# A change to a kernel

A Trainium2 kernel in raw Bass. Each change is traced through the code before it is run; then its result is given, and at the end why.

## The inputs

From the reference program:

~~~python
kernel_name = 'mk_adaln_ffn_d1_seqx_r4_936328'
_drawn_inputs = setup_inputs
def setup_inputs(seed: int=0):
    np.random.seed(seed)
    _w = jnp.asarray
    def _rec_inputs():
        import jax
        import jax.numpy as jnp
        _rk = jax.random.key(seed)
        x = -1.394e-06 + 0.9999 * jax.random.normal(jax.random.fold_in(_rk, 1), (16, 256, 512), jnp.float32)
        _lenS = 256 - jax.random.randint(jax.random.fold_in(_rk, 7), (16,), 0, max(1, 256 // 4) + 1, jnp.int32)
        _lenS2 = 256 - jax.random.randint(jax.random.fold_in(_rk, 8), (16,), 0, max(1, 256 // 4) + 1, jnp.int32)
        cond_2048 = -0.00499425 + 1.0058 * jax.random.normal(jax.random.fold_in(_rk, 11), (16, 512), jnp.float32)
        return (x, cond_2048)
    x, cond_2048 = _rec_inputs()
    def _L0_cond_setup():
        import jax, jax.numpy as jnp
        import numpy as np
        B, T, D = (16, 128, 512)
        key = jax.random.key(seed)
        k0, k1, k2, k3 = jax.random.split(key, 4)
        scale = 1.0 / np.sqrt(D)
        return {'initial_state': jax.random.normal(k0, (B, D), jnp.float32), 'inputs': jax.random.normal(k1, (B, T, D), jnp.float32), 'W_ih': jax.random.normal(k2, (D, 3 * D), jnp.float32) * scale, 'W_hh': jax.random.normal(k3, (D, 3 * D), jnp.float32) * scale, 'b_ih': jnp.zeros((3 * D,), jnp.float32), 'b_hh': jnp.zeros((3 * D,), jnp.float32)}
    _L0_cond_all = _L0_cond_setup()
    _L0_cond_in = {k: v for k, v in _L0_cond_all.items() if k in ('W_ih', 'W_hh', 'b_ih', 'b_hh')}
    del _L0_cond_all
    def _L0_ffn_setup():
        import jax, jax.numpy as jnp
        import numpy as np
        TOP_K = 2
        key = jax.random.key(seed)
        ks = jax.random.split(key, 5)
        B, T, D, E, H = (4, 512, 512, 8, 352)
        s = 1.0 / np.sqrt(D)
        sh = 1.0 / np.sqrt(H)
        return {'x': jax.random.normal(ks[0], (B, T, D), dtype=jnp.float32), 'Wg': jax.random.normal(ks[1], (E, D), dtype=jnp.float32) * s, 'W1': jax.random.normal(ks[2], (E, H, D), dtype=jnp.float32) * s, 'W2': jax.random.normal(ks[3], (E, H, D), dtype=jnp.float32) * s, 'W3': jax.random.normal(ks[4], (E, D, H), dtype=jnp.float32) * sh}
    _L0_ffn_all = _L0_ffn_setup()
    _L0_ffn_in = {k: v for k, v in _L0_ffn_all.items() if k in ('Wg', 'W1', 'W2', 'W3')}
    del _L0_ffn_all
    return {'x': x, 'cond_2048': cond_2048, 'L0_cond_W_ih': _L0_cond_in['W_ih'], 'L0_cond_W_hh': _L0_cond_in['W_hh'], 'L0_cond_b_ih': _L0_cond_in['b_ih'], 'L0_cond_b_hh': _L0_cond_in['b_hh'], 'L0_ffn_Wg': _L0_ffn_in['Wg'], 'L0_ffn_W1': _L0_ffn_in['W1'], 'L0_ffn_W2': _L0_ffn_in['W2'], 'L0_ffn_W3': _L0_ffn_in['W3']}
def setup_inputs(seed=0):
    import zlib
    import numpy as np
    out = dict(_drawn_inputs(seed))
    spreads = {'L0_cond_b_ih': (0.0, 0.1), 'L0_cond_b_hh': (0.0, 0.323)}
    factors = {'cond_2048': 3.616}
    for name, (base, spread) in spreads.items():
        noise = np.random.default_rng([zlib.crc32(name.encode()), seed]).standard_normal(out[name].shape)
        drawn = base * np.exp(spread * noise) if base else spread * noise
        out[name] = jnp.asarray(drawn.astype(out[name].dtype))
    for name, factor in factors.items():
        out[name] = (out[name] * factor).astype(out[name].dtype)
    return out
~~~

## The kernel

This version passes the check below. Parts that the changes do not touch are left out, as marked.

~~~python
from contextlib import ExitStack
import concourse.bass as bass
from concourse import mybir
F32 = mybir.dt.float32
F32R = mybir.dt.float32r
F16 = mybir.dt.float16
I32 = mybir.dt.int32
U32 = mybir.dt.uint32
ALU = mybir.AluOpType
ACT = mybir.ActivationFunctionType
AX_X = mybir.AxisListType.X
AX_XY = mybir.AxisListType.XY
RMAX = bass.bass_isa.ReduceOp.max
P = 128
def gru_moe_kernel(nc, x_feat, x_tok, h0_feat, w_hh, b_feat, w_gate, w_units, w_inproj, out):
    CHUNKS, _, K, TOK = x_feat.shape
    B = h0_feat.shape[2]
    D = K * P
# ... lines 19 to 46 stand in the diff
    FFN_OPS = 4
    with ExitStack() as ctx:
        def sb(name, shape, dt=F32):
            return ctx.enter_context(nc.sbuf_tensor(name, shape, dt))
        def ps(name, shape):
            return ctx.enter_context(nc.psum_tensor(name, shape, F32))
        def sem(name):
            return ctx.enter_context(nc.semaphore(name))
        ident = sb("ident", [P, P])
        iota_e = sb("iota_e", [P, E])
        zeros_r = sb("zeros_r", [P, P], F32R)
        whh = sb("whh", [P, 2, K, M * P], F16)
        bias = sb("bias", [P, 2, M])
        gi_bias = sb("gi_bias", [P, M])
        bhn = sb("bhn", [P, K, B])
        wg_raw = sb("wg_raw", [P, K, E])
        wg = sb("wg", [P, K, P], F32R)
# ... lines 64 to 66 left out
        h_now = sb("h_now", [P, 2, K, B])
        h_parts = sb("h_parts", [P, K, 2, B], F16)
        h_log = sb("h_log", [P, K, TOK])
        rz1 = sb("rz1", [P, 2 * K, B])
        rz = sb("rz", [P, 2 * K, B])
        rzs = sb("rzs", [P, 2 * K, B])
        hn1 = sb("hn1", [P, K, B])
        hn = sb("hn", [P, K, B])
        rh = sb("rh", [P, K, B])
        npre = sb("npre", [P, K, B])
        nt = sb("nt", [P, K, B])
        zh = sb("zh", [P, K, B])
        omz = sb("omz", [P, K, B])
        nmix = sb("nmix", [P, K, B])
        x_raw = sb("x_raw", [P, K, TOK])
        x_split = sb("x_split", [P, 2, K, TOK], F32R)
        wi_split = sb("wi_split", [P, 2, UCOLS], F32R)
        gi = sb("gi", [P, 2, M, TOK])
# ... lines 85 to 91 stand in the diff
        hid_split = sb("hid_split", [P, 2, 2, TOK], F32R)
        scT = sb("scT", [2 * E, TOK])
        score = sb("score", [P, TT, E])
        score1 = sb("score1", [P, TT, E])
        top = sb("top", [P, TT, 8])
        top_i = sb("top_i", [P, TT, 8], U32)
        top_f = sb("top_f", [P, TT, 8])
        gap = sb("gap", [P, TT])
        prob = sb("prob", [P, 2, TT])
        w_1 = sb("w_1", [P, TT, E])
        w_2 = sb("w_2", [P, TT, E])
        w_te = sb("w_te", [P, TT, E])
        wT = sb("wT", [E, TOK])
        w_exp = sb("w_exp", [P, 2, TOK])
        y_sb = sb("y_sb", [P, TT, D])
        w_dram = nc.dram_tensor("w_scratch", [E, TOK], F32, kind="Internal").ap()
        y_ps = ps("y_ps", [P, TT, 512])
        a_ps = ps("a_ps", [P, 512])
# ... lines 110 to 115 stand in the diff
        mag_ready = sem("mag_ready")
        gh_ready = sem("gh_ready")
        gru_ops = sem("gru_ops")
        sig_rz = sem("sig_rz")
        tanh_n = sem("tanh_n")
        x_loaded = sem("x_loaded")
        x_hi = sem("x_hi")
        x_lo = sem("x_lo")
        wi_loaded = sem("wi_loaded")
        wi_hi = sem("wi_hi")
        wi_lo = sem("wi_lo")
        gi_mm = sem("gi_mm")
        gi_ready = sem("gi_ready")
        wu_loaded = sem("wu_loaded")
        wu_hi = sem("wu_hi")
        wu_lo = sem("wu_lo")
        wu_used = sem("wu_used")
        a_mm = sem("a_mm")
        b_mm = sem("b_mm")
        sig_a = sem("sig_a")
        ffn_ops = sem("ffn_ops")
        hid_hi = sem("hid_hi")
        f_hi = sem("f_hi")
        f_lo = sem("f_lo")
        score_mm = sem("score_mm")
        route_ops = sem("route_ops")
        score_T = sem("score_T")
        probs = sem("probs")
        w_T = sem("w_T")
        wT_out = sem("wT_out")
        w_loaded = [sem("w_even_loaded"), sem("w_odd_loaded")]
        y_read = sem("y_read")
        xres_loaded = sem("xres_loaded")
        stored = sem("stored")
# ... lines 150 to 165 stand in the diff
                group(CHUNKS - 1, g, True, False, True)
            finish(CHUNKS - 1)
            start(CHUNKS, False, True)
            with eng.Fori(0, GROUPS) as g:
                group(CHUNKS, g, False, False, True)
            finish(CHUNKS)
        def step_no(c, g, s):
# ... lines 173 to 183 stand in the diff
                eng.wait_ge(const_ready, 2)
            else:
                nc.vector.memset(spare[:], 0.0)
        block = ctx.enter_context(nc.Block())
        @block.sync
        def _(sp):
            sp.dma_start(whh_raw[:], w_hh).then_inc(loaded, 16)
# ... lines 191 to 226 stand in the diff
            pool.wait_ge(const_ready, 1)
            nc.gpsimd.affine_select(out=ident[:], in_=ident[:], compare_op=ALU.not_equal, fill=1.0,
                                    base=0, pattern=[[-1, P]], channel_multiplier=1
                                    ).then_inc(const_ready, 1)
            pool.wait_ge(const_ready, 2)
            pool.wait_ge(setup, 3)
            nc.gpsimd.partition_all_reduce(mags[:, 4:5], mags[:, 2:3], P, RMAX).then_inc(mag_ready, 1)
            nc.gpsimd.partition_all_reduce(mags[:, 5:6], mags[:, 3:4], P, RMAX).then_inc(mag_ready, 1)
            for f in range(CHUNKS):
                if f:
                    pool.wait_ge(stored, 16 * f)
                pool.dma_start(y_sb[:], x_tok[bass.ds(f * TOK, TOK), :].rearrange(
                    "(t p) d -> p t d", p=P)).then_inc(xres_loaded, 16)
                pool.wait_ge(route_ops, N_ROUTE * (f + 1))
                if f:
                    for e in range(2):
                        pool.wait_ge(w_loaded[e], 16 * (E // 2) * f)
# ... lines 244 to 306 stand in the diff
                            nc.scalar.activation(sig[:], a_ps[:], ACT.Sigmoid, scale=scale(SC_IH)
                                                 ).then_inc(sig_a, 1)
                            if i + 1 < UG:
                                split_wu(c, g, i + 1)
# ... lines 311 to 321 stand in the diff
            def chain(ins):
                done[0] += 1
                ins.then_inc(setup, 1)
# ... lines 325 to 330 stand in the diff
            chain(V.tensor_scalar(mags[:, 3:4], mags[:, 3:4], 1.0, None, ALU.max))
            dve.wait_ge(mag_ready, 2)
            chain(V.tensor_scalar(mags[:, 4:6], mags[:, 4:6], 2.0 ** -40, None, ALU.max))
            chain(V.tensor_scalar(sc[:, SC_PW:SC_PH + 1].bitcast(I32), mags[:, 4:6].bitcast(I32),
                                  0x7F800000, None, ALU.bitwise_and))
            chain(V.tensor_scalar(sc[:, SC_W:SC_H + 1].bitcast(I32), sc[:, SC_PW:SC_PH + 1].bitcast(I32),
                                  -1.0, float((127 + 14 + 127) << 23), ALU.mult, ALU.add))
            chain(V.tensor_scalar(sc[:, SC_IH:SC_IH + 1], scale(SC_PH), 2.0 ** -14, None, ALU.mult))
            chain(V.tensor_scalar(sc[:, SC_INV:SC_INV + 1], scale(SC_PW), 2.0 ** -14, scale(SC_IH),
                                  ALU.mult, ALU.mult))
            chain(V.tensor_scalar(sc[:, SC_NH:SC_NH + 1], scale(SC_H), -1.0, None, ALU.mult))
            chain(V.tensor_scalar(whh[:, 0], whh_raw[:], scale(SC_W), None, ALU.mult))
            chain(V.scalar_tensor_tensor(out=whh[:, 1], in0=whh_raw[:], scalar=scale(SC_W),
                                         in1=whh[:, 0], op0=ALU.mult, op1=ALU.subtract))
            chain(V.tensor_scalar(h_now[:, 0], h_now[:, 1], scale(SC_H), None, ALU.mult))
            chain(V.tensor_copy(h_parts[:, :, 0], h_now[:, 0]))
            chain(V.tensor_tensor(h_parts[:, :, 1], h_now[:, 0], h_parts[:, :, 0], ALU.subtract))
            chain(V.tensor_copy(gi_bias[:], bias[:, 0]))
            chain(V.tensor_tensor(gi_bias[:, 0:2 * K], bias[:, 0, 0:2 * K], bias[:, 1, 0:2 * K], ALU.add))
            chain(V.tensor_copy(bhn[:], bias[:, 1, 2 * K:M].unsqueeze(2).to_broadcast([P, K, B])))
            chain(V.memset(zeros_r[:].bitcast(F32), 0.0))
            for k in range(K):
                V.tensor_copy(wg[:, k], zeros_r[:].bitcast(F32))
            for e in range(E):
                chain(V.memset(iota_e[:, e:e + 1], float(e)))
# ... lines 356 to 375 stand in the diff
                    ins.then_inc(route_ops, 1)
                    n[0] += 1
# ... lines 378 to 386 stand in the diff
                settle(nc.vector)
                for t in range(TT):
                    op(V.max(top[:, t], score[:, t]), t == TT - 1)
                settle(nc.vector)
                for t in range(TT):
# ... lines 392 to 397 stand in the diff
                                       ALU.is_equal, ALU.mult), False)
                for t in range(TT):
                    op(V.tensor_scalar(w_2[:, t], iota_e[:], top_f[:, t, 1:2], prob[:, 1, t:t + 1],
                                       ALU.is_equal, ALU.mult), t == TT - 1)
# ... lines 402 to 419 stand in the diff
                at = g * (GS * B) + s * B
# ... lines 421 to 431 stand in the diff
                after(RZ_A)
                op(V.scalar_tensor_tensor(out=rz[:], in0=gh_ps[:, 0:2 * K, 1, :], scalar=inv,
                                          in1=rz1[:], op0=ALU.mult, op1=ALU.add))
                op(V.scalar_tensor_tensor(out=hn1[:], in0=gh_ps[:, 2 * K:M, 0, :], scalar=inv,
                                          in1=bhn[:], op0=ALU.mult, op1=ALU.add))
                after(HN_A)
                op(V.scalar_tensor_tensor(out=hn[:], in0=gh_ps[:, 2 * K:M, 1, :], scalar=inv,
                                          in1=hn1[:], op0=ALU.mult, op1=ALU.add))
                after(HN_B)
                dve.wait_ge(sig_rz, t + 1)
                op(V.tensor_tensor(rh[:], rzs[:, 0:K], hn[:], ALU.mult))
                after(R_HN)
                op(V.tensor_tensor(npre[:], rh[:], gi_c[:, 2 * K:M], ALU.add))
                op(V.tensor_tensor(zh[:], rzs[:, K:2 * K], h_now[:, now], ALU.mult))
                op(V.tensor_scalar(omz[:], rzs[:, K:2 * K], scale(SC_NH), scale(SC_H), ALU.mult, ALU.add))
                after(ONE_Z)
                dve.wait_ge(tanh_n, t + 1)
                op(V.tensor_tensor(nmix[:], nt[:], omz[:], ALU.mult))
                after(N_MIX)
                op(V.tensor_tensor(h_now[:, new], nmix[:], zh[:], ALU.add))
                after(H_NEW)
                op(V.tensor_copy(h_parts[:, :, 0], h_now[:, new]))
                after(H_HI)
# ... lines 455 to 490 stand in the diff
                                            ).then_inc(ffn_ops, 1)
            def finish(c):
                f = c - 1
                dve.wait_ge(wu_used, SPLITS + UNITS * (f + 1))
# ... lines 495 to 509 stand in the diff
                            mm = pe.matmul(gh_ps[:, m].rearrange("p a b -> p (a b)"),
                                           whh[:, part, k, m * P:(m + 1) * P],
# ... lines 512 to 533 stand in the diff
                for i, (a, b) in enumerate(PARTS):
                    for k in range(K):
                        mm = pe.matmul(dst[:], wu_split[:, u % SPLITS, a, col + k * P:col + (k + 1) * P],
                                       f_split[:, b, k], start=(i == 0 and k == 0),
                                       stop=(i == 2 and k == K - 1))
                mm.then_inc(signal, 1)
            def down(c, g, u):
                n = unit_no(c, g, u)
                pe.wait_ge(ffn_ops, FFN_OPS * (n + 1) + HID_LO)
                for t in range(TT):
                    for a, b in PARTS:
                        mm = pe.matmul(y_ps[:, t], hid_split[:, u % 2, a, t * P:(t + 1) * P],
# ... lines 546 to 582 stand in the diff
                            up(c, g, i, b_ps, W2, b_mm)
                        elif kind == "Y" and ffn:
# ... lines 585 to 591 stand in the diff
    import concourse.bacc as bacc
    from concourse import mybir as mb
    from concourse.bass_utils import run_bass_kernel_spmd
    x = np.asarray(x)
# ... lines 596 to 620 stand in the diff
        "x_feat": x_feat,
        "x_tok": x_tok,
        "h0_feat": feat(np.asarray(cond_2048).T),
        "w_hh": feat(np.asarray(L0_cond_W_hh)),
        "b_feat": b_feat,
        "w_gate": feat(np.asarray(L0_ffn_Wg).T),
# ... lines 627 to 633 stand in the diff
    gru_moe_kernel(nc, *args, y)
    r = run_bass_kernel_spmd(nc, [{f"in_{n}": a for n, a in arrays.items()}], core_ids=[0])
    return np.ascontiguousarray(r.results[0]["out_y"].reshape(T, B, D).transpose(1, 0, 2))
~~~

## The check

Each version is built for the chip and then run in the instruction-level simulator with its race detector on. The run must end, and the outputs must be finite and agree with the reference within bounds. A version can fail by a data race, a semaphore race, a deadlock, NaN or inf, wrong values, a read of memory that it has not written, or a refusal by the build. The simulator fills memory that was never written with NaN and refuses most reads of bytes that still belong to an earlier tile.

## Change 1, to the kernel above

~~~diff
--- before.py
+++ after.py
@@ -19,28 +19,35 @@
     M = 3 * K
     E = w_gate.shape[2]
     UNITS = w_units.shape[0]
-    PER_E = UNITS // E
-    GROUPS = w_inproj.shape[0]
+    GROUPS = 2
     STEPS = TOK // B
     GS = STEPS // GROUPS
     UG = UNITS // GROUPS
-    MG = M // GROUPS
+    EG = E // GROUPS
+    HE = UNITS * P // E
+    WI = w_inproj.shape[0]
+    MW = M // WI
+    assert WI == 2 + GROUPS and UG * P == EG * HE
     TT = TOK // P
     W1, W2, W3 = 0, K * P, 2 * K * P
     UCOLS = 3 * K * P
     SPLITS = 3
-    assert UG % SPLITS == 0 and UG % 2 == 0 and MG * K * P == UCOLS
-    BLOCKS = [
-        [("A", 0), ("B", 0), ("G", 0)],
-        [("A", 1), ("B", 1), ("Y", 0)],
-        [("A", 2), ("B", 2)],
-        [("Y", 1), ("A", 3), ("B", 3)],
-        [("G", 1), ("Y", 2), ("A", 4)],
-        [("B", 4), ("Y", 3)],
-        [("A", 5), ("B", 5), ("Y", 4)],
-        [("G", 2), ("Y", 5)],
-    ]
-    assert GS == len(BLOCKS)
+    assert MW * K * P == UCOLS and UG % 2 == 1 and EG % 2 == 0
+    order = []
+    for u in range(UG):
+        order += [("A", u), ("B", u)] + [("Y", u - 1)] * (u > 0)
+        order += [("G", (u - 3) // 3)] * (u in (3, 6))
+    order += [("G", MW - 1), ("Y", UG - 1)]
+    BLOCKS = [order[len(order) * s // GS:len(order) * (s + 1) // GS] for s in range(GS)]
+    def experts_of(u):
+        rows = []
+        for e in range(u * P // HE, ((u + 1) * P - 1) // HE + 1):
+            r0, r1 = max(0, e * HE - u * P), min(P, (e + 1) * HE - u * P)
+            if r0 == 32 and r1 > 64:
+                rows.append((e, r0, 64))
+                r0 = 64
+            rows.append((e, r0, r1))
+        return rows
     (RZ_A, RZ_B, HN_A, HN_B, R_HN, N_PRE, Z_H, ONE_Z, N_MIX, H_NEW, H_HI, H_LO, H_LOG) = range(1, 14)
     GRU_OPS = 13
     (SILU, GATED, WEIGHTED, HID_LO) = range(1, 5)
@@ -85,7 +92,7 @@
         assert M * TOK == K * M * P
         whh_raw = gi[:, 1].rearrange("p a b -> p (a b)").rearrange("p (k m) -> p k m", k=K)
         f_split = sb("f_split", [P, 2, K, TOK], F32R)
-        w_raw = sb("w_raw", [P, UCOLS])
+        w_raw = sb("w_raw", [P, 2, UCOLS])
         wu_split = sb("wu_split", [P, SPLITS, 2, UCOLS], F32R)
         sig = sb("sig", [P, TOK])
         hid = sb("hid", [P, TOK])
@@ -110,6 +117,7 @@
         b_ps = ps("b_ps", [P, 512])
         gh_ps = ps("gh_ps", [P, M, 2, B])
         misc_ps = ps("misc_ps", [P, 512])
+        GI_BANKS = (misc_ps, b_ps, misc_ps)
         loaded = sem("loaded")
         const_ready = sem("const_ready")
         setup = sem("setup")
@@ -150,16 +158,21 @@
         SC_W, SC_H, SC_INV, SC_IH, SC_NH, SC_PW, SC_PH = range(7)
         def scale(i):
             return sc[:, i:i + 1]
-        def walk(eng, start, group, finish):
+        def walk(eng, prep, start, group, finish):
+            prep(0, False)
+            start(-1, True, False)
             with eng.Fori(0, GROUPS) as g:
                 group(-1, g, False, True, False)
+            prep(1, False)
             start(0, True, False)
             with eng.Fori(0, GROUPS) as g:
                 group(0, g, True, True, False)
+            prep(2, False)
             with eng.Fori(1, CHUNKS - 1) as c:
                 start(c, True, True)
                 with eng.Fori(0, GROUPS) as g:
                     group(c, g, True, True, True)
+                prep(c + 2, True)
                 finish(c)
             start(CHUNKS - 1, False, True)
             with eng.Fori(0, GROUPS) as g:
@@ -173,11 +186,15 @@
             return c * STEPS + g * GS + s
         def unit_no(c, g, u):
             return (c - 1) * UNITS + g * UG + u
-        def piece_no(c, g, j):
-            return (c + 1) * M + g * MG + j
-        def group_no(c, g):
-            return (c + 1) * GROUPS + g
+        def wi_no(c, p):
+            return (c + 1) * WI + p
+        def gate_no(c, p, j):
+            return (c + 1) * M + p * MW + j
+        CREDIT = 1
+        def prev_in_ring(n, u):
+            return n - SPLITS if u >= SPLITS else n - u - (UG - u) % SPLITS - ((UG - u) % SPLITS == 0) * SPLITS
         N_ROUTE = 6 + 2 * TT + 3 * TT
+        GAP = 5 + 2 * TT
         N_SETUP = 20 + E
         def settle(eng):
             if eng is nc.sync:
@@ -191,36 +208,38 @@
             sp.dma_start(h_now[:, 1], h0_feat).then_inc(loaded, 16)
             sp.dma_start(bias[:], b_feat).then_inc(loaded, 16)
             sp.dma_start(wg_raw[:], w_gate).then_inc(loaded, 16)
-            def load_x(n):
+            def prep(n, ffn):
                 settle(nc.sync)
-                sp.wait_ge(x_lo, n)
-                sp.dma_start(x_raw[:], x_feat[bass.ds(n, 1)].rearrange("o p k t -> (o p) k t")
+                sp.wait_ge(x_lo, n + CREDIT)
+                sp.dma_start(x_raw[:], x_feat[bass.ds(n % CHUNKS, 1)].rearrange("o p k t -> (o p) k t")
                              ).then_inc(x_loaded, 16)
+                load_wi(wi_no(n - 1, 0), 0, 0, wi_no(n - 1, 0), (n - 2) * UNITS - 1 if ffn else None)
+            def load_wi(w, row, slot, wi_split_no, units):
+                settle(nc.sync)
+                sp.wait_ge(wi_lo, wi_split_no + CREDIT)
+                if units is not None:
+                    settle(nc.sync)
+                    sp.wait_ge(wu_lo, units + 1 + CREDIT)
+                sp.dma_start(w_raw[:, slot], w_inproj[bass.ds(row, 1)].rearrange("o p n -> (o p) n")
+                             ).then_inc(wi_loaded, 16)
             def start(c, proj, ffn):
                 if proj:
-                    load_x(c + 1)
+                    load_wi(wi_no(c, 1), 1, 1, wi_no(c, 0), unit_no(c, 0, 0) if ffn else None)
             def group(c, g, rec, proj, ffn):
                 if proj:
-                    settle(nc.sync)
-                    sp.wait_ge(wi_lo, group_no(c, g))
-                    if ffn:
-                        settle(nc.sync)
-                        sp.wait_ge(wu_lo, unit_no(c, g, 0))
-                    sp.dma_start(w_raw[:], w_inproj[bass.ds(g, 1)].rearrange("o p n -> (o p) n")
-                                 ).then_inc(wi_loaded, 16)
+                    load_wi(wi_no(c, 2 + g), 2 + g, 0, wi_no(c, 1 + g), unit_no(c, g, 0) - 1 if ffn else None)
                 if ffn:
                     for u in range(UG):
                         n = unit_no(c, g, u)
                         settle(nc.sync)
-                        sp.wait_ge(wu_lo, n)
-                        if proj and u == 0:
+                        sp.wait_ge(wu_lo, n + (u == 0) + CREDIT)
+                        if proj and u < 2:
                             settle(nc.sync)
-                            sp.wait_ge(wi_lo, group_no(c, g) + 1)
-                        sp.dma_start(w_raw[:],
+                            sp.wait_ge(wi_lo, wi_no(c, 2 + g) + u + CREDIT)
+                        sp.dma_start(w_raw[:, (u + 1) % 2],
                                      w_units[bass.ds(g * UG + u, 1)].rearrange("o p n -> (o p) n")
                                      ).then_inc(wu_loaded, 16)
-            load_x(0)
-            walk(sp, start, group, lambda c: None)
+            walk(sp, prep, start, group, lambda c: None)
         @block.gpsimd
         def _(pool):
             nc.gpsimd.memset(ident[:], 0.0).then_inc(const_ready, 1)
@@ -244,63 +263,67 @@
                 pool.dma_start(w_dram, wT[:]).then_inc(wT_out, 16)
                 pool.wait_ge(wT_out, 16 * (f + 1))
                 for e in range(E):
-                    n = f * UNITS + (e - 1) * PER_E
-                    if e == 0:
-                        pool.wait_ge(ffn_ops, FFN_OPS * (f * UNITS + 1))
-                    if e > 1:
-                        pool.wait_ge(ffn_ops, FFN_OPS * (n + 1))
+                    last = UNITS * f - 1 if e < 2 else UNITS * f + ((e - 1) * HE - 1) // P
+                    pool.wait_ge(ffn_ops, FFN_OPS * (last + 1) + WEIGHTED)
                     pool.dma_start(w_exp[:, e % 2], w_dram[e:e + 1, :].to_broadcast([P, TOK])
                                    ).then_inc(w_loaded[e % 2], 16)
-                pool.wait_ge(y_read, TT * (f + 1))
+                pool.wait_ge(y_read, TT * (f + 1) + CREDIT)
                 pool.dma_start(out[bass.ds(f * TOK, TOK), :].rearrange("(t p) d -> p t d", p=P),
                                y_sb[:]).then_inc(stored, 16)
             pool.wait_ge(stored, 16 * CHUNKS)
         @block.scalar
         def _(act):
-            def start(c, proj, ffn):
-                if proj:
-                    split_x(c + 1)
-                if ffn:
-                    f = c - 1
-                    act.wait_ge(gru_ops, GRU_OPS * STEPS * c)
-                    act.wait_ge(b_mm, UNITS * f)
-                    nc.scalar.copy(f_split[:, 0], h_log[:]).then_inc(f_hi, 1)
-                    act.wait_ge(route_ops, (N_ROUTE) * f + N_ROUTE - 3 * TT - 1)
-                    nc.scalar.activation(prob[:, 0], gap[:], ACT.Sigmoid).then_inc(probs, 1)
-                    nc.scalar.activation(prob[:, 1], gap[:], ACT.Sigmoid, scale=-1.0).then_inc(probs, 1)
-            def split_x(n):
+            def prep(n, ffn):
                 act.wait_ge(x_loaded, 16 * (n + 1))
-                act.wait_ge(gi_mm, M * n)
+                act.wait_ge(gi_mm, M * n + CREDIT)
                 nc.scalar.copy(x_split[:, 0], x_raw[:]).then_inc(x_hi, 1)
-            def split_wi(c, g):
-                act.wait_ge(wi_loaded, 16 * (group_no(c, g) + 1))
-                act.wait_ge(gi_mm, piece_no(c, g, 0))
-                nc.scalar.copy(wi_split[:, 0], w_raw[:]).then_inc(wi_hi, 1)
+                split_wi(n - 1, 0, 0)
+            def split_wi(c, p, slot):
+                act.wait_ge(wi_loaded, 16 * (wi_no(c, p) + 1))
+                act.wait_ge(gi_mm, gate_no(c, p, 0) + CREDIT)
+                nc.scalar.copy(wi_split[:, 0], w_raw[:, slot]).then_inc(wi_hi, 1)
             def split_wu(c, g, u):
                 n = unit_no(c, g, u)
                 act.wait_ge(wu_loaded, 16 * (n + 1))
-                act.wait_ge(wu_used, n + 1)
-                nc.scalar.copy(wu_split[:, u % SPLITS, 0], w_raw[:]).then_inc(wu_hi, 1)
+                act.wait_ge(wu_used, prev_in_ring(n, u) + 1 + SPLITS)
+                nc.scalar.copy(wu_split[:, u % SPLITS, 0], w_raw[:, (u + 1) % 2]).then_inc(wu_hi, 1)
+            def take_gi(c, p, j, src):
+                act.wait_ge(gi_mm, gate_no(c, p, j) + 1 + CREDIT)
+                m = p * MW + j
+                nc.scalar.activation(gi[:, bass.ds((c + 1) % 2, 1), bass.ds(m, 1), :], src[:], ACT.Identity,
+                                     bias=gi_bias[:, bass.ds(m, 1)]).then_inc(gi_ready, 1)
+            def start(c, proj, ffn):
+                if ffn:
+                    f = c - 1
+                    act.wait_ge(gru_ops, GRU_OPS * STEPS * c + CREDIT)
+                    act.wait_ge(b_mm, UNITS * f + CREDIT)
+                    nc.scalar.copy(f_split[:, 0], h_log[:]).then_inc(f_hi, 1)
+                if proj:
+                    for j in range(MW):
+                        take_gi(c, 0, j, GI_BANKS[j])
+                    split_wi(c, 1, 1)
+                if ffn:
+                    act.wait_ge(route_ops, N_ROUTE * f + GAP)
+                    nc.scalar.activation(prob[:, 0], gap[:], ACT.Sigmoid).then_inc(probs, 1)
+                    nc.scalar.activation(prob[:, 1], gap[:], ACT.Sigmoid, scale=-1.0).then_inc(probs, 1)
+                if proj:
+                    for j in range(MW):
+                        take_gi(c, 1, j, GI_BANKS[j])
             def group(c, g, rec, proj, ffn):
-                if proj:
-                    split_wi(c, g)
                 if ffn:
                     split_wu(c, g, 0)
+                if proj:
+                    split_wi(c, 2 + g, 0)
                 for s in range(GS):
                     if rec:
                         t = step_no(c, g, s)
-                        act.wait_ge(gru_ops, GRU_OPS * t + RZ_B)
+                        act.wait_ge(gru_ops, GRU_OPS * t + RZ_B + CREDIT)
                         nc.scalar.activation(rzs[:], rz[:], ACT.Sigmoid).then_inc(sig_rz, 1)
-                        act.wait_ge(gru_ops, GRU_OPS * t + N_PRE)
+                        act.wait_ge(gru_ops, GRU_OPS * t + N_PRE + CREDIT)
                         nc.scalar.activation(nt[:], npre[:], ACT.Tanh).then_inc(tanh_n, 1)
                     for kind, i in BLOCKS[s]:
                         if kind == "G" and proj:
-                            n = piece_no(c, g, i)
-                            act.wait_ge(gi_mm, n + 1)
-                            nc.scalar.activation(gi[:, bass.ds((c + 1) % 2, 1), bass.ds(g * MG + i, 1), :],
-                                                 misc_ps[:], ACT.Identity,
-                                                 bias=gi_bias[:, bass.ds(g * MG + i, 1)]
-                                                 ).then_inc(gi_ready, 1)
+                            take_gi(c, 2 + g, i, misc_ps)
                         if kind == "A" and ffn:
                             n = unit_no(c, g, i)
                             act.wait_ge(a_mm, n + 1)
@@ -311,11 +334,11 @@
                         if kind == "B" and ffn:
                             n = unit_no(c, g, i)
                             act.wait_ge(ffn_ops, FFN_OPS * (n + 1) + WEIGHTED)
-                            act.wait_ge(wu_used, n + 2)
+                            act.wait_ge(wu_used, n + SPLITS - (1 if i else 0))
                             nc.scalar.copy(hid_split[:, i % 2, 0], hid[:]).then_inc(hid_hi, 1)
+            act.sem_inc(gi_ready, CREDIT)
             act.wait_ge(setup, N_SETUP)
-            split_x(0)
-            walk(act, start, group, lambda c: None)
+            walk(act, prep, start, group, lambda c: None)
         @block.vector
         def _(dve):
             done = [0]
@@ -325,6 +348,9 @@
                 dve.wait_ge(setup, done[0])
             V = nc.vector
             dve.sem_inc(ffn_ops, FFN_OPS)
+            dve.sem_inc(wu_lo, 1 + CREDIT)
+            for credited in (x_lo, wi_lo, gru_ops, y_read):
+                dve.sem_inc(credited, CREDIT)
             dve.wait_ge(loaded, 64)
             chain(V.tensor_reduce(mags[:, 2:3], whh_raw[:], AX_XY, ALU.max, apply_absolute_value=True))
             chain(V.tensor_reduce(mags[:, 3:4], h_now[:, 1], AX_XY, ALU.max, apply_absolute_value=True))
@@ -356,20 +382,22 @@
             chain(V.tensor_copy(wg[:, :, 0:E], wg_raw[:]))
             chain(V.tensor_tensor(wg[:, :, E:2 * E], wg_raw[:], wg[:, :, 0:E].bitcast(F32), ALU.subtract))
             assert done[0] == N_SETUP, done[0]
-            def split_x(n):
+            def prep(n, ffn):
                 dve.wait_ge(x_hi, n + 1)
                 V.tensor_tensor(x_split[:, 1], x_raw[:], x_split[:, 0].bitcast(F32), ALU.subtract
                                 ).then_inc(x_lo, 1)
-            def split_wi(c, g):
-                dve.wait_ge(wi_hi, group_no(c, g) + 1)
-                V.tensor_tensor(wi_split[:, 1], w_raw[:], wi_split[:, 0].bitcast(F32), ALU.subtract
+                split_wi(n - 1, 0, 0)
+            def split_wi(c, p, slot):
+                dve.wait_ge(wi_hi, wi_no(c, p) + 1)
+                V.tensor_tensor(wi_split[:, 1], w_raw[:, slot], wi_split[:, 0].bitcast(F32), ALU.subtract
                                 ).then_inc(wi_lo, 1)
             def split_wu(c, g, u):
                 dve.wait_ge(wu_hi, unit_no(c, g, u) + 1)
-                V.tensor_tensor(wu_split[:, u % SPLITS, 1], w_raw[:],
+                V.tensor_tensor(wu_split[:, u % SPLITS, 1], w_raw[:, (u + 1) % 2],
                                 wu_split[:, u % SPLITS, 0].bitcast(F32), ALU.subtract
                                 ).then_inc(wu_lo, 1)
-            def route(f):
+            def route(c, proj):
+                f = c - 1
                 base = N_ROUTE * f
                 n = [0]
                 def op(ins, wait=True):
@@ -378,9 +406,11 @@
                     if wait:
                         dve.wait_ge(route_ops, base + n[0])
                 dve.wait_ge(score_mm, f + 1)
-                op(V.tensor_copy(scT[:], misc_ps[0:2 * E, :]), False)
+                op(V.tensor_copy(scT[:], a_ps[0:2 * E, :]), False)
+                if proj:
+                    split_wi(c, 1, 1)
                 dve.wait_ge(score_T, f + 1)
-                halves = misc_ps[:, 0:TT * 2 * E].rearrange("p (t e) -> p t e", t=TT)
+                halves = b_ps[:, 0:TT * 2 * E].rearrange("p (t e) -> p t e", t=TT)
                 op(V.tensor_scalar(score1[:], halves[:, :, 0:E], scale(SC_IH), None, ALU.mult))
                 op(V.scalar_tensor_tensor(out=score[:], in0=halves[:, :, E:2 * E], scalar=scale(SC_IH),
                                           in1=score1[:], op0=ALU.mult, op1=ALU.add))
@@ -392,6 +422,7 @@
                     op(V.max_index(top_i[:, t], top[:, t], score[:, t]), t == TT - 1)
                 op(V.tensor_copy(top_f[:], top_i[:]))
                 op(V.tensor_tensor(gap[:], top[:, :, 0], top[:, :, 1], ALU.subtract))
+                assert n[0] == GAP
                 dve.wait_ge(probs, 2 * (f + 1))
                 for t in range(TT):
                     op(V.tensor_scalar(w_1[:, t], iota_e[:], top_f[:, t, 0:1], prob[:, 0, t:t + 1],
@@ -402,18 +433,17 @@
                 for t in range(TT):
                     op(V.tensor_tensor(w_te[:, t], w_1[:, t], w_2[:, t], ALU.add), False)
                 dve.wait_ge(w_T, f + 1)
-                dve.wait_ge(wT_out, 16 * f)
-                op(V.tensor_copy(wT[:], misc_ps[0:E, :]), False)
+                dve.wait_ge(xres_loaded, 16 * c)
+                op(V.tensor_copy(wT[:], a_ps[0:E, :]), False)
                 assert n[0] == N_ROUTE, n[0]
             def start(c, proj, ffn):
-                if proj:
-                    split_x(c + 1)
-                if ffn:
-                    f = c - 1
-                    dve.wait_ge(f_hi, f + 1)
+                if ffn:
+                    dve.wait_ge(f_hi, c)
                     V.tensor_tensor(f_split[:, 1], h_log[:], f_split[:, 0].bitcast(F32), ALU.subtract
                                     ).then_inc(f_lo, 1)
-                    route(f)
+                    route(c, proj)
+                elif proj:
+                    split_wi(c, 1, 1)
             def gru_step(c, g, s):
                 t = step_no(c, g, s)
                 now, new = s % 2, (s + 1) % 2
@@ -421,11 +451,11 @@
                 gi_c = gi[:, bass.ds(c % 2, 1), :, bass.ds(at, B)].rearrange("p o m b -> p (o m) b")
                 inv = scale(SC_INV)
                 def after(k):
-                    dve.wait_ge(gru_ops, GRU_OPS * t + k)
+                    dve.wait_ge(gru_ops, GRU_OPS * t + k + CREDIT)
                 def op(ins):
                     ins.then_inc(gru_ops, 1)
                 if s == 0:
-                    dve.wait_ge(gi_ready, M * (c + 1))
+                    dve.wait_ge(gi_ready, M * (c + 1) + CREDIT)
                 dve.wait_ge(gh_ready, t + 1)
                 op(V.scalar_tensor_tensor(out=rz1[:], in0=gh_ps[:, 0:2 * K, 0, :], scalar=inv,
                                           in1=gi_c[:, 0:2 * K], op0=ALU.mult, op1=ALU.add))
@@ -455,36 +485,37 @@
                 op(V.tensor_tensor(h_parts[:, :, 1], h_now[:, new], h_parts[:, :, 0], ALU.subtract))
                 op(V.tensor_copy(h_log[:, :, bass.ds(at, B)], h_now[:, new]))
             def group(c, g, rec, proj, ffn):
-                if proj:
-                    split_wi(c, g)
                 if ffn:
                     split_wu(c, g, 0)
+                if proj:
+                    split_wi(c, 2 + g, 0)
                 for s in range(GS):
                     if rec:
                         gru_step(c, g, s)
                     for kind, i in BLOCKS[s] if ffn else []:
                         n = unit_no(c, g, i)
+                        at = FFN_OPS * (n + 1)
                         if kind == "A":
                             dve.wait_ge(sig_a, n + 1)
-                            dve.wait_ge(ffn_ops, FFN_OPS * (n + 1))
+                            dve.wait_ge(ffn_ops, at)
                             V.scalar_tensor_tensor(out=hid[:], in0=a_ps[:], scalar=scale(SC_IH),
                                                    in1=sig[:], op0=ALU.mult, op1=ALU.mult
                                                    ).then_inc(ffn_ops, 1)
-                            if i + 1 < UG:
-                                split_wu(c, g, i + 1)
                         if kind == "B":
-                            at = FFN_OPS * (n + 1)
-                            dve.wait_ge(b_mm, n + 1)
+                            dve.wait_ge(b_mm, n + 1 + CREDIT)
                             dve.wait_ge(ffn_ops, at + SILU)
                             V.scalar_tensor_tensor(out=hid[:], in0=b_ps[:], scalar=scale(SC_IH),
                                                    in1=hid[:], op0=ALU.mult, op1=ALU.mult
                                                    ).then_inc(ffn_ops, 1)
-                            e = i // PER_E
-                            if i % PER_E == 0:
-                                dve.wait_ge(w_loaded[e], 16 * ((c - 1) * (E // 2) + g + 1))
-                            dve.wait_ge(ffn_ops, at + GATED)
-                            V.tensor_tensor(hid[:], hid[:], w_exp[:, e],
-                                            ALU.mult).then_inc(ffn_ops, 1)
+                            for e, r0, r1 in experts_of(i):
+                                if e * HE >= i * P:
+                                    dve.wait_ge(w_loaded[e % 2], 16 * ((c - 1) * (E // 2) + g * (EG // 2) + e // 2 + 1))
+                                if r0 == 0:
+                                    dve.wait_ge(ffn_ops, at + GATED)
+                                ins = V.tensor_tensor(hid[r0:r1], hid[r0:r1], w_exp[r0:r1, e % 2], ALU.mult)
+                            ins.then_inc(ffn_ops, 1)
+                            if i + 1 < UG:
+                                split_wu(c, g, i + 1)
                             dve.wait_ge(hid_hi, n + 1)
                             V.tensor_tensor(hid_split[:, i % 2, 1], hid[:],
                                             hid_split[:, i % 2, 0].bitcast(F32), ALU.subtract
@@ -495,15 +526,16 @@
                 dve.wait_ge(xres_loaded, 16 * (f + 1))
                 for t in range(TT):
                     V.tensor_tensor(y_sb[:, t], y_ps[:, t], y_sb[:, t], ALU.add).then_inc(y_read, 1)
-            split_x(0)
-            walk(dve, start, group, finish)
+            walk(dve, prep, start, group, finish)
         @block.tensor
         def _(pe):
             PARTS = ((0, 0), (0, 1), (1, 0))
             pe.sem_inc(wu_used, SPLITS)
+            for credited in (gi_mm, b_mm):
+                pe.sem_inc(credited, CREDIT)
             def recur(c, g, s):
                 t = step_no(c, g, s)
-                pe.wait_ge(gru_ops, GRU_OPS * t)
+                pe.wait_ge(gru_ops, GRU_OPS * t + CREDIT)
                 for m in range(M):
                     for k in range(K):
                         for part in range(2):
@@ -512,22 +544,21 @@
                                            h_parts[:, k].rearrange("p a b -> p (a b)"),
                                            start=(k == 0 and part == 0), stop=(k == K - 1 and part == 1))
                 mm.then_inc(gh_ready, 1)
-            def project(c, g, j):
-                n = piece_no(c, g, j)
+            def project(c, p, j, dst, before):
                 if j == 0:
-                    pe.wait_ge(x_lo, c + 2)
-                    pe.wait_ge(wi_lo, group_no(c, g) + 1)
-                pe.wait_ge(gi_ready, n)
+                    pe.wait_ge(x_lo, c + 2 + CREDIT)
+                    pe.wait_ge(wi_lo, wi_no(c, p) + 1 + CREDIT)
+                pe.wait_ge(gi_ready, gate_no(c, p, j) + 1 - before + CREDIT)
                 for i, (a, b) in enumerate(PARTS):
                     for k in range(K):
-                        mm = pe.matmul(misc_ps[:], wi_split[:, a, (j * K + k) * P:(j * K + k + 1) * P],
+                        mm = pe.matmul(dst[:], wi_split[:, a, (j * K + k) * P:(j * K + k + 1) * P],
                                        x_split[:, b, k], start=(i == 0 and k == 0),
                                        stop=(i == 2 and k == K - 1))
                 mm.then_inc(gi_mm, 1)
             def up(c, g, u, dst, col, signal):
                 n = unit_no(c, g, u)
                 if signal is a_mm:
-                    pe.wait_ge(wu_lo, n + 1)
+                    pe.wait_ge(wu_lo, n + 2 + CREDIT)
                     pe.wait_ge(ffn_ops, FFN_OPS * n + SILU)
                 else:
                     pe.wait_ge(ffn_ops, FFN_OPS * n + GATED)
@@ -546,37 +577,59 @@
                                        wu_split[:, u % SPLITS, b, W3:W3 + D],
                                        start=False, stop=True, skip_group_check=True)
                 mm.then_inc(wu_used, 1)
-            def start(c, proj, ffn):
-                if not ffn:
-                    return
-                f = c - 1
-                pe.wait_ge(y_read, TT * f)
-                for t in range(TT):
-                    pe.matmul(y_ps[:, t], zeros_r[:], wg[:].rearrange("p k n -> p (k n)"), start=True, stop=True,
-                              skip_group_check=True)
+            def scores(f):
                 pe.wait_ge(f_lo, f + 1)
-                pe.wait_ge(gi_ready, M * (c + 1) if not isinstance(c, int) or c < CHUNKS else M * CHUNKS)
+                pe.wait_ge(ffn_ops, FFN_OPS * (UNITS * f + 1))
                 for b in range(2):
                     for k in range(K):
-                        mm = pe.matmul(misc_ps[:], wg[:, k], f_split[:, b, k],
+                        mm = pe.matmul(a_ps[:], wg[:, k], f_split[:, b, k],
                                        start=(b == 0 and k == 0), stop=(b == 1 and k == K - 1))
                 mm.then_inc(score_mm, 1)
                 pe.wait_ge(route_ops, N_ROUTE * f + 1)
                 for t in range(TT):
-                    mm = pe.matmul(misc_ps[:, t * 2 * E:(t + 1) * 2 * E], scT[:, t * P:(t + 1) * P],
-                                      ident[0:2 * E, 0:2 * E])
+                    mm = pe.matmul(b_ps[:, t * 2 * E:(t + 1) * 2 * E], scT[:, t * P:(t + 1) * P],
+                                   ident[0:2 * E, 0:2 * E])
                 mm.then_inc(score_T, 1)
+            def clear_y(f):
+                pe.wait_ge(y_read, TT * f + CREDIT)
+                for t in range(TT):
+                    pe.matmul(y_ps[:, t], zeros_r[:], wg[:].rearrange("p k n -> p (k n)"), start=True, stop=True,
+                              skip_group_check=True)
+            def weights_T(f):
                 pe.wait_ge(route_ops, N_ROUTE * (f + 1) - 1)
                 for t in range(TT):
-                    mm = pe.matmul(misc_ps[0:E, t * P:(t + 1) * P], w_te[:, t], ident[:])
+                    mm = pe.matmul(a_ps[0:E, t * P:(t + 1) * P], w_te[:, t], ident[:])
                 mm.then_inc(w_T, 1)
+                pe.wait_ge(route_ops, N_ROUTE * (f + 1))
+            def start(c, proj, ffn):
+                if proj:
+                    project(c, 0, 0, GI_BANKS[0], 1)
+                    if ffn:
+                        pe.wait_ge(ffn_ops, FFN_OPS * (UNITS * (c - 1) + 1))
+                    project(c, 0, 1, GI_BANKS[1], 2)
+                    project(c, 0, 2, GI_BANKS[2], 2)
+                if ffn:
+                    if proj:
+                        pe.wait_ge(gi_ready, gate_no(c, 0, 2) + CREDIT)
+                    scores(c - 1)
+                    clear_y(c - 1)
+                if proj:
+                    project(c, 1, 0, GI_BANKS[0], 1)
+                    if ffn:
+                        pe.wait_ge(route_ops, N_ROUTE * (c - 1) + 4)
+                    project(c, 1, 1, GI_BANKS[1], 2)
+                if ffn:
+                    weights_T(c - 1)
+                if proj:
+                    project(c, 1, 2, GI_BANKS[2], 2)
+                    pe.wait_ge(gi_ready, gate_no(c, 1, 2) + CREDIT)
             def group(c, g, rec, proj, ffn):
                 for s in range(GS):
                     if rec:
                         recur(c, g, s)
                     for kind, i in BLOCKS[s]:
                         if kind == "G" and proj:
-                            project(c, g, i)
+                            project(c, 2 + g, i, misc_ps, 1)
                         elif kind == "A" and ffn:
                             up(c, g, i, a_ps, W1, a_mm)
                         elif kind == "B" and ffn:
@@ -585,7 +638,7 @@
                             down(c, g, i)
             pe.wait_ge(setup, N_SETUP)
             pe.wait_ge(const_ready, 2)
-            walk(pe, start, group, lambda c: None)
+            walk(pe, lambda n, ffn: None, start, group, lambda c: None)
 def kernel(x, cond_2048, L0_cond_W_ih, L0_cond_W_hh, L0_cond_b_ih, L0_cond_b_hh,
            L0_ffn_Wg, L0_ffn_W1, L0_ffn_W2, L0_ffn_W3):
     import numpy as np
@@ -596,25 +649,20 @@
     B, T, D = x.shape
     K, M = D // P, 3 * D // P
     E, H, _ = np.asarray(L0_ffn_W1).shape
-    STEPS, GROUPS = 32, 4
+    STEPS, WI = 32, 4
     CHUNKS, TOK = T // STEPS, STEPS * B
-    HP = -(-H // P)
     x_tok = np.ascontiguousarray(x.transpose(1, 0, 2)).reshape(T * B, D)
     x_feat = np.ascontiguousarray(x_tok.reshape(CHUNKS, TOK, K, P).transpose(0, 3, 2, 1))
     def feat(w):
         return np.ascontiguousarray(w.reshape(K, P, -1).transpose(1, 0, 2))
-    def padded(w):
-        out = np.zeros((E, HP * P, D), w.dtype)
-        out[:, :H] = w
-        return out.reshape(E * HP, P, D)
-    w1, w2 = padded(np.asarray(L0_ffn_W1)), padded(np.asarray(L0_ffn_W2))
-    w3 = padded(np.asarray(L0_ffn_W3).transpose(0, 2, 1))
+    w1, w2 = np.asarray(L0_ffn_W1).reshape(E * H, D), np.asarray(L0_ffn_W2).reshape(E * H, D)
+    w3 = np.asarray(L0_ffn_W3).transpose(0, 2, 1).reshape(-1, P, D)
     def up_unit(w):
         return w.reshape(-1, P, K, P).transpose(0, 3, 2, 1).reshape(-1, P, K * P)
     w_units = np.ascontiguousarray(np.concatenate([up_unit(w1), up_unit(w2), w3], axis=2))
     w_ih = np.asarray(L0_cond_W_ih)
     w_inproj = np.ascontiguousarray(
-        w_ih.reshape(K, P, GROUPS, M // GROUPS, P).transpose(2, 1, 3, 0, 4)).reshape(GROUPS, P, -1)
+        w_ih.reshape(K, P, WI, M // WI, P).transpose(2, 1, 3, 0, 4)).reshape(WI, P, -1)
     b_feat = np.ascontiguousarray(
         np.stack([np.asarray(L0_cond_b_ih), np.asarray(L0_cond_b_hh)]).reshape(2, M, P).transpose(2, 0, 1))
     arrays = {
@@ -627,7 +675,7 @@
         "w_units": w_units,
         "w_inproj": w_inproj,
     }
-    nc = bacc.Bacc("TRN2", target_bir_lowering=False, num_devices=1, dynamic_dma_scratch_size=8192)
+    nc = bacc.Bacc("TRN2", target_bir_lowering=False, num_devices=1, dynamic_dma_scratch_size=4096)
     args = [nc.dram_tensor(f"in_{n}", a.shape, mb.dt.from_np(a.dtype), kind="ExternalInput").ap()
             for n, a in arrays.items()]
     y = nc.dram_tensor("out_y", (T * B, D), mb.dt.float32, kind="ExternalOutput").ap()
~~~

### Trace

1. The diff in order.
 - Constants: GROUPS 4→2, so GS=16, UNITS=22, UG=11, EG=4, HE=352, WI=4, MW=3. BLOCKS is generated, and `experts_of` splits partition rows.
 - `w_raw` becomes `[P, 2, UCOLS]`. GI_BANKS names misc_ps and b_ps.
 - `walk` gains `prep`. `wi_no`, `gate_no`, `prev_in_ring`, CREDIT and GAP appear.
 - SP: `prep`, `load_wi`, `start` and `group` touch x_raw, w_raw slots, x_loaded, wi_loaded and wu_loaded.
 - Pool: w_exp waits and the y_read credit.
 - Scalar: `take_gi`, `split_wi` with a slot, reordered `start`, new hid_split and wu_split waits.
 - Vector: initial credits, route on a_ps/b_ps, per-expert multiplies.
 - Tensor: scores, clear_y, weights_T, projections over two banks.
 - Host: unpadded units, WI=4, DMA scratch 8192→4096.

2. Shapes. UG*P = 1408 = EG*HE, and MW*K*P = 1536 = UCOLS. H*E = 2816 = 22*128 rows, so the unpadded reshape gives 22 units. These agree with the assertions.

3. SBUF room. The printed tensors add to about 222,176 bytes per partition after w_raw grows by 6,144. With 4,096 of scratch that is 226,272 of 229,376, leaving about 3,100. Lines 64 to 66, which include small scalars, are left out, so the total cannot be closed. Net growth is 2,048.

4. `experts_of`: unit 2 gives e0 rows 0–96 and e1 rows 96–128. Unit 5 gives 0–64 and 64–128. Unit 8 gives 0–32, then 32–64 and 64–128 by the special case. Both inputs of each multiply share a start partition, so the two-quadrant hang does not arise.

5. wu_split ring. Group 2 restarts at slot 0 while units 9 and 10 held slots 0 and 1. `prev_in_ring`: u=0 gives n-2 (unit 9), u=1 gives n-2 (unit 10), u=2 gives n-5 (unit 8). Slots match, and `+ 1 + SPLITS` over a counter started at SPLITS means that unit's down has finished.

6. hid_split. Units 10 and 0 both use half 0, in succession. For i=0 the wait is n + 3, which is n downs done; for i>0 it is n + 2, so unit n-2 is done. Both hold.

7. w_exp. Before expert e≥2 the pool waits for the unit holding row (e-1)*352-1, the last user of e-2, through WEIGHTED. For e<2 it waits for the last unit of the preceding chunk. Closed by `FFN_OPS * (last + 1) + WEIGHTED`.

8. PSUM in `start`. b_ps is written by gate 1, then by the score transposes after `gi_ready, gate_no(c, 0, 2) + CREDIT`, which means gates 0 and 1 have been taken. Project(1,1) reuses b_ps after route op 4, later than both reads of `halves`. a_ps for scores waits for all earlier FFN operations. No overlap found.

9. w_raw slots with FFN. Unit u goes to slot (u+1)%2. wu_lo starts at 2, so the load of u>0 waits for n-1 splits, which frees unit n-2. For u=0, n splits free unit 10. For u=1 the extra wait on `wi_no(c, 2 + g) + 1 + CREDIT` frees part 2+g. The p=3 load needs n0-1 splits, which covers unit 9. Slot ownership holds in FFN chunks.

10. w_raw slots without FFN, chunk c=-1. Is slot 0 free before p=3 overwrites p=2? p=0 goes to slot 0 (wi_lo≥1), p=1 to slot 1 (wi_lo≥1), and p=2 to slot 0 with wi_no(-1,1)+1 = 2, so p=0 has been split. For g=1, p=3 goes to slot 0 with wi_no(-1,2)+1 = 3, which is the credit plus the splits of p=0 and p=1. The split of p=2 would bring wi_lo to 4 and is not required. No unit load lies between, and `settle` on SP only waits for const_ready.

11. Timing of step 10. Scalar copies p=2 only after `gi_mm, gate_no(c, p, 0) + CREDIT` = 7, so after all six gates of p=0 and p=1. The p=3 DMA may start as soon as p=1 is split. It is therefore unordered with the p=2 DMA and with both reads of p=2: a data race on w_raw slot 0. Chunk c=0 repeats it.

12. Completion counts. wi_loaded is one semaphore for both slots. The p=0 load waits for wi_lo≥1, met by Vector's initial credit; the p=1 load waits for `wi_no(c, 0) + CREDIT` = 1 as well, met by the same credit. Both DMAs are thus in flight, each adding 16 to wi_loaded, while Scalar waits for 16 and then reads slot 0. Does the shared SP queue order them? The Trainium skill, on DMA, says completion is not FIFO per issuing engine and that two DMAs in flight sharing a semaphore can let an early wait pass on the later one's increments. It asks for one semaphore per in-flight slot. So increments from p=1 can help satisfy the wait meant for p=0.

13. The same pattern holds for wu_loaded: with w_raw double buffered, unit u loads after n-1 splits, so units n-1 and n can be in flight while Scalar waits for 16*n. Before the change one buffer allowed only one such load at a time. The w_exp loads, two in flight, already use `w_loaded` even and odd.

14. x_loaded: load n waits for x_lo n+1, which is n splits, so only one is in flight. That one is sound.

15. Ranking. Two faults stand: the unordered increments on wi_loaded, met at the first wait of the projection (p=0 against p=1), and the overwrite of slot 0 by p=3, met later in chunk -1. The first exists from the first two weight loads and recurs for every unit. The forecast is a semaphore race, with the data race on w_raw as the alternative should DMAs of one queue be taken as finishing in order.

Verdict before the run: it fails with a semaphore race (chance of passing: 4 in 100).

### Result

The version failed with a semaphore race.

~~~text
SemaphoreRace: Activation (I-790) waits for semaphore $111 wi_loaded >= 16, which can be met by SP (I-61) (incremented it to 16) and also by SP (I-64) (incremented it to 32): on hardware the wait may pass after either.
~~~

## Trying a fix

Step 12 found it: I-61 is part 0's load, I-64 part 1's, and either can raise wi_loaded to the 16 Activation awaits. Step 13 names wu_loaded's twin. Repair: one semaphore per slot, keeping both loads in flight. Slot 0 also needs step 11's missing wait.

~~~diff
--- before.py
+++ after.py
@@ -130,10 +130,10 @@
         x_hi = sem("x_hi")
         x_lo = sem("x_lo")
-        wi_loaded = sem("wi_loaded")
+        wi_loaded = [sem("wi_loaded_0"), sem("wi_loaded_1")]
         wi_hi = sem("wi_hi")
         wi_lo = sem("wi_lo")
         gi_mm = sem("gi_mm")
         gi_ready = sem("gi_ready")
-        wu_loaded = sem("wu_loaded")
+        wu_loaded = [sem("wu_loaded_0"), sem("wu_loaded_1")]
         wu_hi = sem("wu_hi")
         wu_lo = sem("wu_lo")
@@ -189,4 +189,10 @@
         def wi_no(c, p):
             return (c + 1) * WI + p
+        def wi_loads(c, p, slot):
+            if slot:
+                return c + 2
+            return (c + 1) * (WI - 1) + (1 if isinstance(p, int) and p == 0 else p)
+        def wu_loads(c, g, u):
+            return ((c - 1) * GROUPS + g) * ((UG + 1 - u % 2) // 2) + u // 2 + 1
         def gate_no(c, p, j):
             return (c + 1) * M + p * MW + j
@@ -222,5 +228,5 @@
                     sp.wait_ge(wu_lo, units + 1 + CREDIT)
                 sp.dma_start(w_raw[:, slot], w_inproj[bass.ds(row, 1)].rearrange("o p n -> (o p) n")
-                             ).then_inc(wi_loaded, 16)
+                             ).then_inc(wi_loaded[slot], 16)
             def start(c, proj, ffn):
                 if proj:
@@ -228,5 +234,5 @@
             def group(c, g, rec, proj, ffn):
                 if proj:
-                    load_wi(wi_no(c, 2 + g), 2 + g, 0, wi_no(c, 1 + g), unit_no(c, g, 0) - 1 if ffn else None)
+                    load_wi(wi_no(c, 2 + g), 2 + g, 0, wi_no(c, 2 + g), unit_no(c, g, 0) - 1 if ffn else None)
                 if ffn:
                     for u in range(UG):
@@ -234,10 +240,10 @@
                         settle(nc.sync)
                         sp.wait_ge(wu_lo, n + (u == 0) + CREDIT)
-                        if proj and u < 2:
+                        if u < 2:
                             settle(nc.sync)
-                            sp.wait_ge(wi_lo, wi_no(c, 2 + g) + u + CREDIT)
+                            sp.wait_ge(wi_lo, (wi_no(c, 2 + g) + u if proj else wi_no(CHUNKS - 1, u)) + CREDIT)
                         sp.dma_start(w_raw[:, (u + 1) % 2],
                                      w_units[bass.ds(g * UG + u, 1)].rearrange("o p n -> (o p) n")
-                                     ).then_inc(wu_loaded, 16)
+                                     ).then_inc(wu_loaded[(u + 1) % 2], 16)
             walk(sp, prep, start, group, lambda c: None)
         @block.gpsimd
@@ -280,10 +286,10 @@
                 split_wi(n - 1, 0, 0)
             def split_wi(c, p, slot):
-                act.wait_ge(wi_loaded, 16 * (wi_no(c, p) + 1))
+                act.wait_ge(wi_loaded[slot], 16 * wi_loads(c, p, slot))
                 act.wait_ge(gi_mm, gate_no(c, p, 0) + CREDIT)
                 nc.scalar.copy(wi_split[:, 0], w_raw[:, slot]).then_inc(wi_hi, 1)
             def split_wu(c, g, u):
                 n = unit_no(c, g, u)
-                act.wait_ge(wu_loaded, 16 * (n + 1))
+                act.wait_ge(wu_loaded[(u + 1) % 2], 16 * wu_loads(c, g, u))
                 act.wait_ge(wu_used, prev_in_ring(n, u) + 1 + SPLITS)
                 nc.scalar.copy(wu_split[:, u % SPLITS, 0], w_raw[:, (u + 1) % 2]).then_inc(wu_hi, 1)
~~~

Each slot's next load now follows the split of its previous contents, so no semaphore has two loads in flight. The last `prep` loads an unused part 0 into slot 0; unit 1 of chunk CHUNKS - 1 now waits for its split too. Part 0's extra split brings wi_lo to 34, exactly that wait. New risk lies in per-slot counts: three parts per chunk, six and five units per group. A fault hidden elsewhere remains possible. Chance of passing: 77 in 100.

The patched version passed the check.

The pass confirms the patch as a whole. The overwrite in step 11 and the overwrite of the last `prep`'s part 0 in chunk 7 were not run alone, so the runs do not show that either of those two waits is needed, and the patched version was not run on a chip. The patch cures the race. It orders slightly too much: p=2's load now waits for p=1's split in slot 1, giving up that overlap, and chunk 7's u=0 wait is redundant.

## Why change 1 failed

The Trainium skill's page "DMA: Bandwidth & Descriptors" decides the case: completion is not FIFO per issuing engine, so a later DMA's engine increments can fill an earlier count, and it asks for one semaphore per in-flight slot. Before the change each weight load waited for every earlier split, so one was in flight. By that page the data could be wrong on a chip too: it reports stale data, seen on trn2 in one test program, where two DMAs in flight shared a semaphore.

The trace in hindsight. The forecast was right; step 12 decided it, naming the p=0 and p=1 pair, and step 13 rightly extends it to `wu_loaded`, for the loads with u > 1, and for u = 1 where `proj` is False.

Step 9, "Slot ownership holds in FFN chunks", is false. With CHUNKS = 8, `prep(8)` puts p=0 in slot 0, but chunk 7 has `proj` False, so unit 133 (u=1) waits only for `wu_lo >= 134`, not for that split. The patched version adds `wi_lo >= 34`. So step 15's "Two faults stand" should be three. Its "recurs for every unit" is too wide: the load for u=0 waits for n splits, so the wait for unit 10 of a group has no later load in flight.

Step 3's "222,176" is 222,048 for the printed tensors, leaving 3,232; its total still rests on left-out lines.

Steps 10 and 11 are right about p=3 overwriting p=2; in the patched version p=3 waits for `wi_lo >= 4` in chunk -1.

To carry over. When a DMA landing buffer is doubled, check every wait on a completion count: a later load that adds to the same semaphore and that the wait does not count must be ordered after that wait or after the increments it counts; otherwise another semaphore, such as one per slot, is a cure. Recheck every load's release wait against the last user of its slot, including chunks where a flag such as `proj` is off.
